# A change to a kernel

A Trainium2 kernel in Tile for eight cores. Each change is traced through the code before it is run; then its result is given, and at the end why.

## The inputs

From the reference program:

~~~python
kernel_name = 'mk_xattn_ffn_d1_seqx_r4_842b16'
~~~

The reference program's inputs, by name, type and shape, before any split over the cores:

~~~text
x: bfloat16 [8, 512, 256]
ctx_1024: bfloat16 [8, 512, 256]
L0_xattn_wq: bfloat16 [256, 256]
L0_xattn_bq: bfloat16 [256]
L0_xattn_wk: bfloat16 [256, 256]
L0_xattn_bk: bfloat16 [256]
L0_xattn_wv: bfloat16 [256, 256]
L0_xattn_bv: bfloat16 [256]
L0_xattn_wo: bfloat16 [256, 256]
L0_xattn_bo: bfloat16 [256]
L0_ffn_Wg: bfloat16 [256, 8]
L0_ffn_bg: bfloat16 [8]
L0_ffn_W1: bfloat16 [8, 256, 512]
L0_ffn_b1: bfloat16 [8, 512]
L0_ffn_W2: bfloat16 [8, 512, 256]
L0_ffn_b2: bfloat16 [8, 256]
~~~

## The kernel

This version passes the check below. Lines that stand in the diff are not repeated here, as marked.

~~~python
import ml_dtypes
import numpy as np
import concourse.bass as bass
import concourse.tile as tile
from concourse import mybir
BF = mybir.dt.bfloat16
F32 = mybir.dt.float32
# ... lines 8 to 122 stand in the diff
                for o in range(2):
                    nc.tensor.transpose(pt[:, kb, o * 128 : (o + 1) * 128], w_sb[k][:, o, kb * 128 : (kb + 1) * 128], ident)
            if k in "qk":
                o_ap, i_ap = dst[:, :, :, 0:16], pt[:].rearrange("p k (h d) -> p k h d", d=16)
            else:
                o_ap, i_ap = dst[:], pt[:]
            if eng is nc.scalar:
# ... lines 130 to 163 stand in the diff
                for kb in range(2):
                    nc.tensor.matmul(p_[:, ti, :], lhsT=ctxT[:, kb, t * 128 : (t + 1) * 128], rhs=wvT[:, kb, :], start=kb == 0, stop=kb == 1)
            nc.vector.tensor_tensor(
                out=vaug[:, 2 * t2 : 2 * t2 + 2, :, 0:16],
                in0=p_[:].rearrange("p t (h d) -> p t h d", d=16),
# ... lines 169 to 193 stand in the diff
            for qb in range(4):
                for g in range(4):
                    for j in range(4):
                        p_ = psM((128, T))
                        nc.tensor.matmul(
                            p_[:], lhsT=qT[32 * j : 32 * j + 32, g, qb * 128 : (qb + 1) * 128],
                            rhs=kT[32 * j : 32 * j + 32, g, :], start=True, stop=True,
                        )
                        nc.vector.tensor_reduce(out=mneg[:, qb, j, g : g + 1], in_=p_[:], axis=AX.X, op=ALU.max)
            nc.vector.tensor_scalar(out=mnb[:], in0=mneg[:], scalar1=-1.0, scalar2=None, op0=ALU.mult)
            for j in range(4):
                p_ = psM((4, T), BF)
                for qb in range(4):
                    nc.tensor.transpose(p_[:, qb * 128 : (qb + 1) * 128], mnb[:, qb, j, :], ident)
                mT = wk.tile([4, T], BF, name="mT")
# ... lines 209 to 346 stand in the diff
~~~

## The check

Each version is built for the chip and then run in the instruction-level simulator with its race detector on. The run must end, and the outputs must be finite and agree with the reference within bounds. A version can fail by a data race, a semaphore race, a deadlock, NaN or inf, wrong values, a read of memory that it has not written, or a refusal by the build. The simulator fills memory that was never written with NaN and refuses most reads of bytes that still belong to an earlier tile. Tile gives a tile its slot at its first write; tiles of one tag take their slots in the order in which the code first writes them, while other ready work may be reordered; a deadlock over slots is found when the kernel is built.

## Change 1, to the kernel above

~~~diff
--- before.py
+++ after.py
@@ -8,115 +8,114 @@
 ACT = mybir.ActivationFunctionType
 ALU = mybir.AluOpType
 AX = mybir.AxisListType
+ET = mybir.EngineType
 NH, DH, D, T, E, HID = 16, 16, 256, 512, 8, 512
-NCH = 2
-QC = T // NCH
-NQB = QC // 128
+NC = 4
 SAFE = 64.0
 def input_shard_spec():
     ax = ("core_a", "core_b", "hbm")
     return {"x": (ax, None, None), "ctx_1024": (ax, None, None)}
 def _consts():
-    c = np.zeros((128, 128 + 64), np.float32)
+    c = np.zeros((128, 128 + 128 + 128), np.float32)
     c[:, :128] = np.eye(128)
-    for g in range(4):
-        for j in range(4):
-            c[32 * j : 32 * j + 16, 128 + g * 16 + 4 * g + j] = 1.0
+    for j in range(4):
+        c[32 * j + 16, 128 + 32 * j : 128 + 32 * j + 32] = 1.0
+        for g in range(4):
+            c[32 * j : 32 * j + 16, 256 + 32 * g + j] = 1.0
     return c.astype(ml_dtypes.bfloat16)
 def kernel(tc: tile.TileContext, ins: dict, outs: list) -> None:
     nc = tc.nc
     out = outs[0]
     consts_d = nc.inline_tensor(_consts(), name="kconsts")
     nc.scalar.preload_act_table_set("natural_log_exp_and_others")
+    gd = [nc.dram_tensor(f"gdram{c}", [E, 128], BF) for c in range(NC)]
     with (
         tc.sbuf_pool(name="res", bufs=1) as res,
         tc.sbuf_pool(name="pt", bufs=6) as ptp,
         tc.sbuf_pool(name="wk", bufs=2) as wk,
         tc.psum_pool(name="ps", bufs=2) as ps,
+        tc.manual_schedule(engines={ET.PE, ET.Activation}),
     ):
         def psS(dt=F32, shape=(128, 2, 512)):
-            return ps.tile(list(shape), dt, tag="s", name="s")
+            return ps.tile(list(shape), dt, tag="s", name="s", bufs=3)
         def psM(shape, dt=F32):
-            return ps.tile(list(shape), dt, tag="m", name="m")
+            return ps.tile(list(shape), dt, tag="m", name="m", bufs=2)
         x_sb = res.tile([128, 4, D], BF, name="x_sb")
         ctx_sb = res.tile([128, 4, D], BF, name="ctx_sb")
         w_sb = {k: res.tile([128, 2, D], BF, name="w_" + k) for k in "qkvo"}
-        cst = res.tile([128, 192], BF, name="cst")
+        cst = res.tile([128, 384], BF, name="cst")
         b1r = res.tile([32, 128], BF, name="b1r")
         bqr = res.tile([4, 128], BF, name="bqr")
         bkr = res.tile([4, 128], BF, name="bkr")
         bv_bc = res.tile([128, D], BF, name="bv_bc")
-        bo_bc = res.tile([128, D], BF, name="bo_bc")
         bg_bc = res.tile([128, E], BF, name="bg_bc")
         wg_sb = res.tile([128, 2, E], BF, name="wg_sb")
-        b2_sb = res.tile([E, D], BF, name="b2_sb")
+        b2_sb = res.tile([128, D], BF, name="b2_sb")
         w1_sb = res.tile([128, 2 * E, HID], BF, name="w1_sb")
         w2_sb = res.tile([128, 4 * E, D], BF, name="w2_sb")
-        ident = cst[:, 0:128]
-        nc.sync.dma_start(out=ctx_sb[:], in_=ins["ctx_1024"][0].rearrange("(t p) d -> p t d", p=128))
-        nc.scalar.dma_start(out=x_sb[:], in_=ins["x"][0].rearrange("(t p) d -> p t d", p=128))
-        nc.gpsimd.dma_start(out=cst[:], in_=consts_d[:, :])
+        wqT = res.tile([128, 2, NH, 32], BF, name="wqT")
+        wkT = res.tile([128, 2, NH, 32], BF, name="wkT")
+        wvT = res.tile([128, 2, D], BF, name="wvT")
+        wop = res.tile([128, 2, NH, 32], BF, name="wop")
+        woT = res.tile([128, 4, D], BF, name="woT")
+        vaug = res.tile([128, 4, NH, 32], BF, name="vaug")
+        qT = res.tile([128, 4, T], BF, name="qT")
+        kT = res.tile([128, 4, T], BF, name="kT")
+        ident, sel, blk = cst[:, 0:128], cst[:, 128:256], cst[:, 256:384]
+        xv = ins["x"][0].rearrange("(t p) d -> p t d", p=128)
         def wload(eng, k):
             eng.dma_start(out=w_sb[k][:], in_=ins["L0_xattn_w" + k].rearrange("(o p) i -> p o i", p=128))
-        wload(nc.sync, "k")
-        wload(nc.scalar, "q")
-        wload(nc.sync, "v")
         nc.gpsimd.memset(bqr[:], 0.0)
         nc.gpsimd.memset(bkr[:], 0.0)
         nc.gpsimd.memset(bkr[:].rearrange("g (j d) -> g j d", d=32)[:, :, 16:17], 1.0)
+        nc.scalar.dma_start(out=x_sb[:, 0:1, :], in_=xv[:, 0:1, :])
+        nc.sync.dma_start(out=cst[:], in_=consts_d[:, :])
+        nc.sync.dma_start(out=ctx_sb[:], in_=ins["ctx_1024"][0].rearrange("(t p) d -> p t d", p=128))
+        wload(nc.scalar, "k")
+        wload(nc.sync, "q")
         nc.gpsimd.dma_start(out=bqr[:].rearrange("g (j d) -> g j d", d=32)[:, :, 0:16], in_=ins["L0_xattn_bq"].rearrange("(g j d) -> g j d", g=4, j=4))
         nc.gpsimd.dma_start(out=bkr[:].rearrange("g (j d) -> g j d", d=32)[:, :, 0:16], in_=ins["L0_xattn_bk"].rearrange("(g j d) -> g j d", g=4, j=4))
+        wload(nc.scalar, "v")
+        nc.sync.dma_start(out=x_sb[:, 1:4, :], in_=xv[:, 1:4, :])
+        nc.gpsimd.dma_start(out=bv_bc[:], in_=ins["L0_xattn_bv"][:].partition_broadcast(128))
         nc.sync.dma_start(out=b1r[:], in_=ins["L0_ffn_b1"].rearrange("e (h p) -> (e h) p", p=128))
-        nc.gpsimd.dma_start(out=bv_bc[:], in_=ins["L0_xattn_bv"][:].partition_broadcast(128))
         wload(nc.sync, "o")
-        nc.gpsimd.dma_start(out=bo_bc[:], in_=ins["L0_xattn_bo"][:].partition_broadcast(128))
         nc.gpsimd.dma_start(out=bg_bc[:], in_=ins["L0_ffn_bg"][:].partition_broadcast(128))
         nc.sync.dma_start(out=wg_sb[:], in_=ins["L0_ffn_Wg"].rearrange("(k p) e -> p k e", p=128))
-        nc.sync.dma_start(out=b2_sb[:], in_=ins["L0_ffn_b2"][:, :])
         w1v = ins["L0_ffn_W1"].rearrange("e (k p) h -> p (e k) h", p=128)
         w2v = ins["L0_ffn_W2"].rearrange("e (h p) d -> p (e h) d", p=128)
         for i in range(2):
             nc.sync.dma_start(out=w1_sb[:, 8 * i : 8 * i + 8, :], in_=w1v[:, 8 * i : 8 * i + 8, :])
+        for i in range(2):
             nc.sync.dma_start(out=w2_sb[:, 16 * i : 16 * i + 16, :], in_=w2v[:, 16 * i : 16 * i + 16, :])
-        wqT = res.tile([128, 2, NH, 32], BF, name="wqT")
-        wkT = res.tile([128, 2, NH, 32], BF, name="wkT")
-        wvT = res.tile([128, 2, D], BF, name="wvT")
-        woT = res.tile([128, 2, D], BF, name="woT")
-        vaug = res.tile([128, 4, NH, 17], BF, name="vaug")
-        nc.gpsimd.memset(wkT[:], 0.0)
+        cpw = res.tile([128, 8], F32, name="cpw")
+        cex = res.tile([128, 8], F32, name="cex")
+        iot = res.tile([128, E], F32, name="iot")
+        onec = res.tile([128, 1], BF, name="onec")
+        gTs = res.tile([128, NC, 128], BF, name="gTs")
+        gpad = res.tile([128, NC, 128], BF, name="gpad")
+        nc.vector.memset(wkT[:], 0.0)
+        nc.vector.memset(cpw[:], -0.5)
         nc.gpsimd.memset(wqT[:], 0.0)
-        nc.gpsimd.memset(vaug[:, :, :, 16:17], 1.0)
-        def layernorm(src, nb, tagp):
-            st = wk.tile([128, nb, 6], F32, name="st" + tagp)
-            mv = wk.tile([128, nb, 2], F32, name="mv" + tagp)
-            rs = wk.tile([128, nb], F32, name="rs" + tagp)
-            xn = wk.tile([128, nb, D], BF, name="xn" + tagp)
-            for b in range(nb):
-                nc.vector.bn_stats(out=st[:, b, :], in_=src[:, b, :])
-            for b in range(nb):
-                nc.vector.bn_aggr(out=mv[:, b, :], in_=st[:, b, :])
-            ve = wk.tile([128, nb], F32, name="ve" + tagp)
-            nc.vector.tensor_scalar(out=ve[:], in0=mv[:, :, 1], scalar1=1e-5, scalar2=None, op0=ALU.add)
-            nc.scalar.activation(out=rs[:], in_=ve[:], func=ACT.Ln)
-            nc.scalar.activation(out=rs[:], in_=rs[:], func=ACT.Exp, scale=-0.5)
-            for b in range(nb):
-                nc.vector.tensor_scalar(
-                    out=xn[:, b, :], in0=src[:, b, :], scalar1=mv[:, b, 0:1], scalar2=rs[:, b : b + 1],
-                    op0=ALU.subtract, op1=ALU.mult,
-                )
-            return xn
-        def transpose_tok(src, nb, eng, name, pool):
-            dst = pool.tile([128, 2, nb * 128], BF, name=name)
-            pt = psM((128, 2, nb * 128), BF)
-            for k in range(2):
-                for b in range(nb):
-                    nc.tensor.transpose(pt[:, k, b * 128 : (b + 1) * 128], src[:, b, k * 128 : (k + 1) * 128], ident)
-            if eng is nc.scalar:
-                nc.scalar.copy(out=dst[:], in_=pt[:])
-            else:
-                nc.vector.tensor_copy(out=dst[:], in_=pt[:])
-            return dst
-        ctxT = transpose_tok(ctx_sb, 4, nc.scalar, "ctxT", res)
+        nc.gpsimd.memset(vaug[:, :, :, 16:32], 1.0)
+        nc.gpsimd.memset(wop[:], 0.0)
+        nc.gpsimd.memset(cex[:], float(np.e))
+        nc.gpsimd.memset(b2_sb[:], 0.0)
+        nc.gpsimd.memset(gpad[:], 0.0)
+        nc.gpsimd.memset(onec[:], 1.0)
+        for e in range(E):
+            nc.gpsimd.memset(iot[:, e : e + 1], float(e))
+        nc.sync.dma_start(out=b2_sb[0:E, :], in_=ins["L0_ffn_b2"][:, :])
+        def ln_rows(src, dst, tg):
+            st = wk.tile([128, 6], F32, name="st" + tg)
+            mv = wk.tile([128, 2], F32, name="mv" + tg)
+            ve = wk.tile([128, 1], F32, name="ve" + tg)
+            rs = wk.tile([128, 1], F32, name="rs" + tg)
+            nc.vector.bn_stats(out=st[:], in_=src)
+            nc.vector.bn_aggr(out=mv[:], in_=st[:])
+            nc.vector.tensor_scalar(out=ve[:], in0=mv[:, 1:2], scalar1=1e-5, scalar2=None, op0=ALU.add)
+            nc.gpsimd.tensor_tensor(out=rs[:], in0=ve[:], in1=cpw[:, 0:1], op=ALU.pow)
+            nc.vector.tensor_scalar(out=dst, in0=src, scalar1=mv[:, 0:1], scalar2=rs[:, 0:1], op0=ALU.subtract, op1=ALU.mult)
         def wtrans(k, dst, eng):
             pt = psM((128, 2, D), BF)
             for kb in range(2):
@@ -130,34 +129,35 @@
                 nc.scalar.copy(out=o_ap, in_=i_ap)
             else:
                 nc.vector.tensor_copy(out=o_ap, in_=i_ap)
-        wtrans("k", wkT, nc.scalar)
-        xn = layernorm(x_sb, 4, "1")
-        wtrans("q", wqT, nc.scalar)
-        wtrans("v", wvT, nc.scalar)
-        bpt = psM((128, 40), BF)
-        nc.tensor.transpose(bpt[:, 0:32], b1r[:], ident[0:32, 0:32])
-        nc.tensor.transpose(bpt[:, 32:36], bqr[:], ident[0:4, 0:4])
-        nc.tensor.transpose(bpt[:, 36:40], bkr[:], ident[0:4, 0:4])
+        xn = res.tile([128, 4, D], BF, name="xn")
+        xnT = res.tile([128, 2, T], BF, name="xnT")
+        ctxT = res.tile([128, 2, T], BF, name="ctxT")
         bT = res.tile([128, 40], F32, name="bT")
-        nc.vector.tensor_copy(out=bT[:], in_=bpt[:])
-        xnT = transpose_tok(xn, 4, nc.vector, "xnT", res)
-        qT = res.tile([128, 4, T], BF, name="qT")
-        kT = res.tile([128, 4, T], BF, name="kT")
-        def qkproj(wT, src, dst, boff):
-            wv_ = wT[:].rearrange("p k h d -> p k (h d)")
-            for g2 in range(2):
-                p_ = psS()
-                for gi in range(2):
-                    g = 2 * g2 + gi
-                    for kb in range(2):
-                        nc.tensor.matmul(p_[:, gi, :], lhsT=wv_[:, kb, g * 128 : (g + 1) * 128], rhs=src[:, kb, :], start=kb == 0, stop=kb == 1)
-                    if gi == 0:
-                        nc.vector.tensor_scalar(out=dst[:, g, :], in0=p_[:, gi, :], scalar1=bT[:, boff + g : boff + g + 1], scalar2=None, op0=ALU.add)
-                    else:
-                        nc.scalar.activation(out=dst[:, g, :], in_=p_[:, gi, :], func=ACT.Identity, bias=bT[:, boff + g : boff + g + 1])
-        qkproj(wkT, ctxT, kT, 36)
-        qkproj(wqT, xnT, qT, 32)
-        for t2 in range(2):
+        wqv = wqT[:].rearrange("p k h d -> p k (h d)")
+        wkv = wkT[:].rearrange("p k h d -> p k (h d)")
+        def q_trans(c):
+            pt = psM((128, 2, 128), BF)
+            for k in range(2):
+                nc.tensor.transpose(pt[:, k, :], xn[:, c, k * 128 : (k + 1) * 128], ident)
+            nc.vector.tensor_copy(out=xnT[:, :, c * 128 : (c + 1) * 128], in_=pt[:])
+        def q_proj(c):
+            p_ = psM((128, 4, 128))
+            for g in range(4):
+                for kb in range(2):
+                    nc.tensor.matmul(p_[:, g, :], lhsT=wqv[:, kb, g * 128 : (g + 1) * 128], rhs=xnT[:, kb, c * 128 : (c + 1) * 128], start=kb == 0, stop=kb == 1)
+            nc.vector.tensor_tensor(
+                out=qT[:, :, c * 128 : (c + 1) * 128], in0=p_[:],
+                in1=bT[:, 32:36].rearrange("p (g o) -> p g o", o=1).to_broadcast([128, 4, 128]), op=ALU.add,
+            )
+        def k_proj(g, eng):
+            p_ = psM((128, T))
+            for kb in range(2):
+                nc.tensor.matmul(p_[:], lhsT=wkv[:, kb, g * 128 : (g + 1) * 128], rhs=ctxT[:, kb, :], start=kb == 0, stop=kb == 1)
+            if eng is nc.vector:
+                nc.vector.tensor_scalar(out=kT[:, g, :], in0=p_[:], scalar1=bT[:, 36 + g : 37 + g], scalar2=None, op0=ALU.add)
+            else:
+                nc.scalar.activation(out=kT[:, g, :], in_=p_[:], func=ACT.Identity, bias=bT[:, 36 + g : 37 + g])
+        def v_proj(t2):
             p_ = psM((128, 2, D))
             for ti in range(2):
                 t = 2 * t2 + ti
@@ -169,25 +169,207 @@
                 in1=bv_bc[:].rearrange("p (o h d) -> p o h d", o=1, d=16).to_broadcast([128, 2, NH, DH]),
                 op=ALU.add,
             )
-        wtrans("o", woT, nc.vector)
+        def bias_trans():
+            bpt = psM((128, 40), BF)
+            nc.tensor.transpose(bpt[:, 32:36], bqr[:], ident[0:4, 0:4])
+            nc.tensor.transpose(bpt[:, 36:40], bkr[:], ident[0:4, 0:4])
+            nc.tensor.transpose(bpt[:, 0:32], b1r[:], ident[0:32, 0:32])
+            nc.vector.tensor_copy(out=bT[:], in_=bpt[:])
+        def wo_prep():
+            for o in range(2):
+                pt = psM((128, 4, 128), BF)
+                for g in range(4):
+                    nc.tensor.transpose(pt[:, g, :], wop[:, o, 4 * g : 4 * g + 4, :].rearrange("p h d -> p (h d)"), ident)
+                nc.vector.tensor_copy(out=woT[:, :, o * 128 : (o + 1) * 128], in_=pt[:])
+            nc.sync.dma_start(out=woT[16:17, 0, :], in_=ins["L0_xattn_bo"].rearrange("(o d) -> o d", o=1))
+        def S(i):
+            c, g = divmod(i, 4)
+            ss = [psS(), psS()]
+            for kb in range(4):
+                for j in range(4):
+                    nc.tensor.matmul(
+                        ss[j // 2][:, j % 2, kb * 128 : (kb + 1) * 128],
+                        lhsT=kT[32 * j : 32 * j + 32, g, kb * 128 : (kb + 1) * 128],
+                        rhs=qT[32 * j : 32 * j + 32, g, c * 128 : (c + 1) * 128],
+                        start=True, stop=True,
+                    )
+            return ss
+        def EXP(s_):
+            pt = ptp.tile([128, 2, 4, 128], BF, name="pt")
+            nc.scalar.activation(out=pt[:].rearrange("p a b q -> p a (b q)"), in_=s_[:], func=ACT.Exp, scale=0.25)
+            return pt
+        U = [res.tile([128, 4, 128], BF, name=f"U{c}") for c in range(NC)]
+        def PV(i, pts):
+            c, g = divmod(i, 4)
+            pv = psM((128, 128))
+            for kb in range(4):
+                for j in range(4):
+                    nc.tensor.matmul(
+                        pv[32 * j : 32 * j + 32, :], lhsT=vaug[:, kb, 4 * g + j, :], rhs=pts[j // 2][:, j % 2, kb, :],
+                        start=kb == 0, stop=kb == 3,
+                    )
+            nc.vector.tensor_copy(out=U[c][:, g, :], in_=pv[:])
+        x1 = [res.tile([128, D], F32, name=f"x1_{c}") for c in range(NC)]
+        xn2T = [res.tile([128, 2, 128], BF, name=f"xn2T{c}") for c in range(NC)]
+        ha = [res.tile([128, E, 4, 128], BF, name=f"ha{c}") for c in range(NC)]
+        G = [res.tile([128, E, 128], BF, name=f"G{c}") for c in range(NC)]
+        attnT = [res.tile([128, 4, 128], BF, name=f"attnT{c}") for c in range(NC)]
+        xn2 = [res.tile([128, D], BF, name=f"xn2_{c}") for c in range(NC)]
+        def ch_sel(c):
+            z = psM((128, 512))
+            nc.tensor.matmul(z[:], lhsT=sel, rhs=U[c][:].rearrange("p g q -> p (g q)"), start=True, stop=True)
+            rz = wk.tile([128, 512], BF, name="rz")
+            with nc.allow_low_precision("softmax scale"):
+                nc.vector.reciprocal(out=rz[:], in_=z[:])
+            nc.vector.tensor_tensor(out=attnT[c][:].rearrange("p g q -> p (g q)"), in0=U[c][:].rearrange("p g q -> p (g q)"), in1=rz[:], op=ALU.mult)
+        def ch_out(c):
+            p_ = psM((128, D))
+            for g in range(4):
+                nc.tensor.matmul(p_[:], lhsT=attnT[c][:, g, :], rhs=woT[:, g, :], start=g == 0, stop=g == 3)
+            nc.vector.tensor_tensor(out=x1[c][:], in0=p_[:], in1=x_sb[:, c, :], op=ALU.add)
+            ln_rows(x1[c][:], xn2[c][:], "2")
+        def ch_tr(c):
+            pt = psM((128, 2, 128), BF)
+            for k in range(2):
+                nc.tensor.transpose(pt[:, k, :], xn2[c][:, k * 128 : (k + 1) * 128], ident)
+            nc.vector.tensor_copy(out=xn2T[c][:], in_=pt[:])
+        def ch_lg(c):
+            lg = psM((128, E))
+            for kb in range(2):
+                nc.tensor.matmul(lg[:], lhsT=xn2T[c][:, kb, :], rhs=wg_sb[:, kb, :], start=kb == 0, stop=kb == 1)
+            z = wk.tile([128, E], F32, name="z")
+            nc.vector.tensor_tensor(out=z[:], in0=lg[:], in1=bg_bc[:], op=ALU.add)
+            m8 = wk.tile([128, 8], F32, name="m8")
+            ix = wk.tile([128, 8], mybir.dt.uint32, name="ix")
+            nc.vector.max(out=m8[:], in_=z[:])
+            nc.vector.max_index(out=ix[:], in_max=m8[:], in_values=z[:])
+            P = nc.gpsimd
+            zs = wk.tile([128, E], F32, name="zs")
+            P.tensor_scalar(out=zs[:], in0=z[:], scalar1=m8[:, 0:1], scalar2=0.2, op0=ALU.subtract, op1=ALU.mult)
+            pr = wk.tile([128, E], F32, name="pr")
+            P.tensor_tensor(out=pr[:], in0=cex[:], in1=zs[:], op=ALU.pow)
+            ixf = wk.tile([128, 2], F32, name="ixf")
+            P.tensor_copy(out=ixf[:], in_=ix[:, 0:2])
+            mk = wk.tile([128, E], F32, name="mk")
+            mk2 = wk.tile([128, E], F32, name="mk2")
+            P.tensor_scalar(out=mk[:], in0=iot[:], scalar1=ixf[:, 0:1], scalar2=None, op0=ALU.is_equal)
+            P.tensor_scalar(out=mk2[:], in0=iot[:], scalar1=ixf[:, 1:2], scalar2=None, op0=ALU.is_equal)
+            P.tensor_tensor(out=mk[:], in0=mk[:], in1=mk2[:], op=ALU.add)
+            ssum = wk.tile([128, 1], F32, name="ssum")
+            nc.vector.tensor_reduce(out=ssum[:], in_=pr[:], axis=AX.X, op=ALU.add)
+            pm = wk.tile([128, E], F32, name="pm")
+            P.tensor_tensor(out=pm[:], in0=pr[:], in1=mk[:], op=ALU.mult)
+            den = wk.tile([128, 1], F32, name="den")
+            nc.vector.tensor_reduce(out=den[:], in_=pm[:], axis=AX.X, op=ALU.add)
+            nc.vector.scalar_tensor_tensor(out=den[:], in0=ssum[:], scalar=1e-9, in1=den[:], op0=ALU.mult, op1=ALU.add)
+            nc.vector.reciprocal(out=den[:], in_=den[:])
+            nc.vector.tensor_scalar(out=gpad[:, c, 0:E], in0=pm[:], scalar1=den[:, 0:1], scalar2=None, op0=ALU.mult)
+        def ch_gt(c):
+            gp = psM((128, 128), BF)
+            nc.tensor.transpose(gp[:], gpad[:, c, :], ident)
+            nc.vector.tensor_copy(out=gTs[:, c, :], in_=gp[:])
+            nc.sync.dma_start(out=gd[c][:, :], in_=gTs[0:E, c, :])
+            nc.sync.dma_start(out=G[c][:], in_=gd[c][:, :].partition_broadcast(128))
+        def w1_unit(c, e, pool):
+            hp = pool((128, 4, 128)) if pool is psM else psS()[:, 0, :].rearrange("p (h q) -> p h q", h=4)
+            for hb in range(4):
+                for kb in range(2):
+                    nc.tensor.matmul(hp[:, hb, :], lhsT=w1_sb[:, 2 * e + kb, hb * 128 : (hb + 1) * 128], rhs=xn2T[c][:, kb, :], start=kb == 0, stop=kb == 1)
+            nc.vector.tensor_tensor(
+                out=ha[c][:, e], in0=hp[:] if pool is psM else hp,
+                in1=bT[:, 4 * e : 4 * e + 4].rearrange("p (h o) -> p h o", o=1).to_broadcast([128, 4, 128]), op=ALU.add,
+            )
         sq = res.tile([128, 2, 4, T], BF, name="sq")
-        nc.gpsimd.tensor_tensor(out=sq[:, 0], in0=qT[:], in1=qT[:], op=ALU.mult)
-        nc.vector.tensor_tensor(out=sq[:, 1], in0=kT[:], in1=kT[:], op=ALU.mult)
-        n2 = psS()
-        for i in range(2):
+        def guard_sq():
+            nc.gpsimd.tensor_tensor(out=sq[:, 1], in0=kT[:], in1=kT[:], op=ALU.mult)
+            nc.gpsimd.tensor_tensor(out=sq[:, 0], in0=qT[:], in1=qT[:], op=ALU.mult)
+        mxt = res.tile([128, 2], F32, name="mxt")
+        def guard_n2(i):
+            n2 = psM((128, T))
             for g in range(4):
-                nc.tensor.matmul(n2[0:16, i, :], lhsT=cst[:, 128 + 16 * g : 144 + 16 * g], rhs=sq[:, i, g, :], start=g == 0, stop=g == 3)
-        mx = res.tile([16, 2], F32, name="mx")
-        nc.vector.tensor_reduce(out=mx[:], in_=n2[0:16], axis=AX.X, op=ALU.max)
-        fl = res.tile([16, 1], BF, name="fl")
-        nc.vector.tensor_scalar(out=fl[:], in0=mx[:, 0:1], scalar1=mx[:, 1:2], scalar2=float((4 * SAFE) ** 2), op0=ALU.mult, op1=ALU.is_gt)
-        ones = res.tile([16, 1], BF, name="ones")
-        nc.vector.memset(ones[:], 1.0)
-        fp = psM((1, 1))
-        nc.tensor.matmul(fp[:], lhsT=fl[:], rhs=ones[:], start=True, stop=True)
+                nc.tensor.matmul(n2[32 * g : 32 * g + 32, :], lhsT=blk[:, 32 * g : 32 * g + 32], rhs=sq[:, i, g, :], start=True, stop=True)
+            nc.vector.tensor_reduce(out=mxt[:, i : i + 1], in_=n2[:], axis=AX.X, op=ALU.max)
         fi = res.tile([1, 1], mybir.dt.int32, name="fi")
-        nc.vector.tensor_copy(out=fi[:], in_=fp[:])
-        flag = nc.values_load(fi[0:1, 0:1], min_val=0, max_val=16)
+        def guard_flag():
+            fl = res.tile([128, 1], BF, name="fl")
+            nc.vector.tensor_scalar(out=fl[:], in0=mxt[:, 0:1], scalar1=mxt[:, 1:2], scalar2=float((4 * SAFE) ** 2), op0=ALU.mult, op1=ALU.is_gt)
+            fp = psM((1, 1))
+            nc.tensor.matmul(fp[:], lhsT=fl[:], rhs=onec[:], start=True, stop=True)
+            nc.vector.tensor_copy(out=fi[:], in_=fp[:])
+        wtrans("k", wkT, nc.scalar)
+        for t2 in range(2):
+            pt = psS(BF, (128, 2, 256))
+            for k in range(2):
+                for b in range(2):
+                    nc.tensor.transpose(pt[:, k, b * 128 : (b + 1) * 128], ctx_sb[:, 2 * t2 + b, k * 128 : (k + 1) * 128], ident)
+            if t2 == 0:
+                nc.scalar.copy(out=ctxT[:, :, 0:256], in_=pt[:])
+            else:
+                nc.vector.tensor_copy(out=ctxT[:, :, 256:512], in_=pt[:])
+        ln_rows(x_sb[:, 0, :], xn[:, 0, :], "1")
+        wtrans("q", wqT, nc.scalar)
+        bias_trans()
+        q_trans(0)
+        k_proj(0, nc.scalar)
+        q_proj(0)
+        nxt = S(0)
+        wtrans("v", wvT, nc.vector)
+        k_proj(1, nc.vector)
+        for c in range(1, 4):
+            ln_rows(x_sb[:, c, :], xn[:, c, :], "1")
+        nc.gpsimd.tensor_copy(out=wop[:, :, :, 0:16], in_=w_sb["o"][:].rearrange("p o (h d) -> p o h d", d=16))
+        body = {}
+        def at(i, *fs):
+            body.setdefault(i, []).extend(fs)
+        at(0, lambda: v_proj(0), lambda: v_proj(1), lambda: k_proj(2, nc.vector))
+        at(1, lambda: k_proj(3, nc.vector), lambda: q_trans(1))
+        at(2, lambda: q_proj(1), lambda: q_trans(2))
+        at(3, lambda: q_proj(2), lambda: q_trans(3), lambda: q_proj(3))
+        at(4, lambda: wo_prep())
+        at(6, lambda: guard_n2(1))
+        at(9, lambda: guard_n2(0))
+        at(10, lambda: guard_flag())
+        spec = []
+        def att(i, *fs):
+            spec.append((i, fs))
+        for c in range(3):
+            b = 4 * c + 4
+            att(b, lambda c=c: ch_sel(c))
+            att(b + 1, lambda c=c: ch_out(c))
+            att(b + 3, lambda c=c: ch_tr(c), lambda c=c: ch_lg(c))
+            att(b + 5, lambda c=c: ch_gt(c))
+        w1s = {}
+        order = [(c, e) for c in range(4) for e in range(8)]
+        n_in = 0
+        for b in range(7, 16):
+            w1s[b] = order[n_in : n_in + 2]
+            n_in += 2
+        def attention(nxt, fillers):
+            prev = None
+            for i in range(16):
+                p0 = EXP(nxt[0])
+                n2 = S(i + 1) if i < 15 else None
+                p1 = EXP(nxt[1])
+                w = list(w1s.get(i, []))
+                if prev is not None:
+                    PV(i - 1, prev)
+                if fillers:
+                    for f in body.get(i, []):
+                        f()
+                if w:
+                    w1_unit(*w[0], psM)
+                for b, fs in spec:
+                    if b == i:
+                        for f in fs:
+                            f()
+                for ce in w[1:]:
+                    w1_unit(*ce, psM)
+                if i == 4 and fillers:
+                    guard_sq()
+                prev, nxt = (p0, p1), n2
+            PV(15, prev)
+        attention(nxt, True)
+        flag = nc.values_load(fi[0:1, 0:1], min_val=0, max_val=128)
         with tc.If(flag > 0):
             mneg = res.tile([128, 4, 4, 4], F32, name="mneg")
             mnb = res.tile([128, 4, 4, 4], BF, name="mnb")
@@ -209,138 +391,60 @@
                 nc.vector.tensor_copy(out=mT[:], in_=p_[:])
                 for g in range(4):
                     nc.sync.dma_start(out=qT[32 * j + 16 : 32 * j + 17, g, :], in_=mT[g : g + 1, :])
-        xb = res.tile([128, 4, D], F32, name="xb")
-        nc.gpsimd.tensor_tensor(out=xb[:], in0=x_sb[:], in1=bo_bc[:].rearrange("p (o d) -> p o d", o=1).to_broadcast([128, 4, D]), op=ALU.add)
-        x1s, xn2Ts, gates = [], [], []
-        for c in range(NCH):
-            attn = wk.tile([128, NQB, D], BF, name="attn")
-            for h8 in range(2):
-                pv = ps.tile([128, NQB, 8, 17], F32, tag="pv", name="pv")
-                for hp4 in range(4):
-                    hp = 4 * h8 + hp4
-                    g, j0 = hp // 2, 2 * (hp % 2)
-                    pts = []
-                    for u in range(2):
-                        s_ = psS()
-                        for kk in range(2):
-                            kb = 2 * u + kk
-                            for hi in range(2):
-                                r = 32 * (j0 + hi)
-                                nc.tensor.matmul(
-                                    s_[:, hi, kk * QC : (kk + 1) * QC],
-                                    lhsT=kT[r : r + 32, g, kb * 128 : (kb + 1) * 128],
-                                    rhs=qT[r : r + 32, g, c * QC : (c + 1) * QC],
-                                    start=True, stop=True,
-                                )
-                        pt = ptp.tile([128, 2, 2, QC], BF, name="pt")
-                        nc.scalar.activation(out=pt[:].rearrange("p a b q -> p a (b q)"), in_=s_[:], func=ACT.Exp, scale=0.25)
-                        pts.append(pt)
-                    for hi in range(2):
-                        hh = 2 * hp4 + hi
-                        for qb in range(NQB):
-                            for kb in range(4):
-                                nc.tensor.matmul(
-                                    pv[:, qb, hh, :],
-                                    lhsT=pts[kb // 2][:, hi, kb % 2, qb * 128 : (qb + 1) * 128],
-                                    rhs=vaug[:, kb, 8 * h8 + hh, :],
-                                    start=kb == 0, stop=kb == 3,
-                                )
-                rc = wk.tile([128, NQB, 8], F32, name="rc")
-                nc.vector.reciprocal(out=rc[:], in_=pv[:, :, :, 16])
-                nc.vector.tensor_tensor(
-                    out=attn[:].rearrange("p b (h d) -> p b h d", d=16)[:, :, 8 * h8 : 8 * h8 + 8, :],
-                    in0=pv[:, :, :, 0:16],
-                    in1=rc[:].rearrange("p b (h o) -> p b h o", o=1).to_broadcast([128, NQB, 8, 16]),
-                    op=ALU.mult,
+            attention(S(0), False)
+        rest = order[n_in:]
+        done = 0
+        rg = [list(range(8))]
+        every = [res.tile([128, 8, D], BF, name=f"every{c}") for c in range(NC)]
+        mine = [res.tile([128, D], BF, name=f"mine{c}") for c in range(NC)]
+        def gelu(c, e2):
+            hT = ptp.tile([128, 2, 4, 128], BF, name="hT")
+            nc.scalar.activation(out=hT[:].rearrange("p a b q -> p (a b q)"), in_=ha[c][:, 2 * e2 : 2 * e2 + 2].rearrange("p a b q -> p (a b q)"), func=ACT.Gelu)
+            hg = ptp.tile([128, 2, 4, 128], BF, name="hg")
+            for a in range(2):
+                eng = nc.gpsimd if (a == 1 and e2 % 4 != 3) else nc.vector
+                eng.tensor_tensor(
+                    out=hg[:, a], in0=hT[:, a],
+                    in1=G[c][:, 2 * e2 + a, :].rearrange("p (o q) -> p o q", o=1).to_broadcast([128, 4, 128]), op=ALU.mult,
                 )
-            attnT = transpose_tok(attn, NQB, nc.vector, "attnT", wk)
-            p_ = psM((128, NQB, D))
-            for qb in range(NQB):
-                for cb in range(2):
-                    nc.tensor.matmul(p_[:, qb, :], lhsT=attnT[:, cb, qb * 128 : (qb + 1) * 128], rhs=woT[:, cb, :], start=cb == 0, stop=cb == 1)
-            x1 = res.tile([128, NQB, D], F32, name=f"x1_{c}")
-            nc.vector.tensor_tensor(out=x1[:], in0=p_[:], in1=xb[:, c * NQB : (c + 1) * NQB, :], op=ALU.add)
-            xn2 = layernorm(x1, NQB, "2")
-            xn2T = transpose_tok(xn2, NQB, nc.vector, f"xn2T_{c}", res)
-            lg = psM((128, NQB, E))
-            for qb in range(NQB):
-                for kb in range(2):
-                    nc.tensor.matmul(lg[:, qb, :], lhsT=xn2T[:, kb, qb * 128 : (qb + 1) * 128], rhs=wg_sb[:, kb, :], start=kb == 0, stop=kb == 1)
-            z = wk.tile([128, NQB, E], F32, name="z")
-            nc.vector.tensor_tensor(out=z[:], in0=lg[:], in1=bg_bc[:].rearrange("p (o e) -> p o e", o=1).to_broadcast([128, NQB, E]), op=ALU.add)
-            m8 = wk.tile([128, NQB, 8], F32, name="m8")
-            ix = wk.tile([128, NQB, 8], mybir.dt.uint32, name="ix")
-            for qb in range(NQB):
-                nc.vector.max(out=m8[:, qb, :], in_=z[:, qb, :])
-                nc.vector.max_index(out=ix[:, qb, :], in_max=m8[:, qb, :], in_values=z[:, qb, :])
-            zs = wk.tile([128, NQB, E], F32, name="zs")
-            nc.vector.tensor_tensor(out=zs[:], in0=z[:], in1=m8[:, :, 0:1].to_broadcast([128, NQB, E]), op=ALU.subtract)
-            pr = wk.tile([128, NQB, E], F32, name="pr")
-            nc.scalar.activation(out=pr[:], in_=zs[:], func=ACT.Exp, scale=0.2)
-            ssum = wk.tile([128, NQB], F32, name="ssum")
-            nc.vector.tensor_reduce(out=ssum[:], in_=pr[:], axis=AX.X, op=ALU.add)
-            ixf = wk.tile([128, NQB, 2], F32, name="ixf")
-            nc.vector.tensor_copy(out=ixf[:], in_=ix[:, :, 0:2])
-            mk = wk.tile([128, NQB, E], F32, name="mk")
-            mk2 = wk.tile([128, NQB, E], F32, name="mk2")
-            if c == 0:
-                iot = res.tile([128, E], F32, name="iot")
-                for e in range(E):
-                    nc.gpsimd.memset(iot[:, e : e + 1], float(e))
-            iob = iot[:].rearrange("p (o e) -> p o e", o=1).to_broadcast([128, NQB, E])
-            nc.vector.tensor_tensor(out=mk[:], in0=iob, in1=ixf[:, :, 0:1].to_broadcast([128, NQB, E]), op=ALU.is_equal)
-            nc.vector.tensor_tensor(out=mk2[:], in0=iob, in1=ixf[:, :, 1:2].to_broadcast([128, NQB, E]), op=ALU.is_equal)
-            nc.vector.tensor_tensor(out=mk[:], in0=mk[:], in1=mk2[:], op=ALU.add)
-            nc.vector.tensor_tensor(out=pr[:], in0=pr[:], in1=mk[:], op=ALU.mult)
-            den = wk.tile([128, NQB], F32, name="den")
-            nc.vector.tensor_reduce(out=den[:], in_=pr[:], axis=AX.X, op=ALU.add)
-            nc.vector.scalar_tensor_tensor(out=den[:], in0=ssum[:], scalar=1e-9, in1=den[:], op0=ALU.mult, op1=ALU.add)
-            nc.vector.reciprocal(out=den[:], in_=den[:])
-            gt = res.tile([128, NQB, E], F32, name=f"gt_{c}")
-            nc.vector.tensor_tensor(out=gt[:], in0=pr[:], in1=den[:].rearrange("p (b o) -> p b o", o=1).to_broadcast([128, NQB, E]), op=ALU.mult)
-            gb = wk.tile([128, NQB, E], BF, name="gb")
-            nc.vector.tensor_copy(out=gb[:], in_=gt[:])
-            gp = psM((E, NQB * 128), BF)
-            for qb in range(NQB):
-                nc.tensor.transpose(gp[:, qb * 128 : (qb + 1) * 128], gb[:, qb, :], ident)
-            gT = wk.tile([E, NQB * 128], BF, name="gT")
-            nc.vector.tensor_copy(out=gT[:], in_=gp[:])
-            b2p = psM((128, NQB, D))
-            for qb in range(NQB):
-                nc.tensor.matmul(b2p[:, qb, :], lhsT=gT[:, qb * 128 : (qb + 1) * 128], rhs=b2_sb[:], start=True, stop=True)
-            nc.vector.tensor_tensor(out=x1[:], in0=b2p[:], in1=x1[:], op=ALU.add)
-            x1s.append(x1)
-            xn2Ts.append(xn2T)
-            gates.append(gt)
-        rg = [list(range(8))]
-        for c in range(NCH):
-            x1, xn2T, gt = x1s[c], xn2Ts[c], gates[c]
-            mine = res.tile([128, NQB, D], BF, name=f"mine{c}")
-            for e in range(E):
-                hps = ps.tile([128, 4, QC], F32, tag="s", name="s")
+            return hg
+        ys = {}
+        def w2(c, e2, hg):
+            if e2 == 0:
+                ys[c] = psS()[:, 0, 0:D]
+                nc.tensor.matmul(ys[c], lhsT=gTs[:, c, :], rhs=b2_sb[:], start=True, stop=False)
+            for a in range(2):
                 for hb in range(4):
-                    for kb in range(2):
-                        nc.tensor.matmul(hps[:, hb, :], lhsT=w1_sb[:, 2 * e + kb, hb * 128 : (hb + 1) * 128], rhs=xn2T[:, kb, :], start=kb == 0, stop=kb == 1)
-                ha = wk.tile([128, 4, QC], BF, name="ha")
-                nc.vector.tensor_tensor(
-                    out=ha[:], in0=hps[:], in1=bT[:, 4 * e : 4 * e + 4].rearrange("p (h o) -> p h o", o=1).to_broadcast([128, 4, QC]), op=ALU.add
-                )
-                hT = wk.tile([128, 4, QC], BF, name="hT")
-                nc.scalar.activation(out=hT[:], in_=ha[:], func=ACT.Gelu)
-                yp = psM((128, NQB, D))
-                for qb in range(NQB):
-                    for hb in range(4):
-                        nc.tensor.matmul(yp[:, qb, :], lhsT=hT[:, hb, qb * 128 : (qb + 1) * 128], rhs=w2_sb[:, 4 * e + hb, :], start=hb == 0, stop=hb == 3)
-                dst = mine if e == E - 1 else x1
-                for qb in range(NQB):
-                    nc.vector.scalar_tensor_tensor(out=dst[:, qb, :], in0=yp[:, qb, :], scalar=gt[:, qb, e : e + 1], in1=x1[:, qb, :], op0=ALU.mult, op1=ALU.add)
-            every = res.tile([128, 8, NQB * D], BF, name=f"every{c}")
-            with tc.collective(replica_groups=rg, shared_outs=[every[:]], sems=1) as cc:
+                    nc.tensor.matmul(ys[c], lhsT=hg[:, a, hb, :], rhs=w2_sb[:, 4 * (2 * e2 + a) + hb, :], start=False, stop=(e2 == 3 and a == 1 and hb == 3))
+        def fin(c):
+            nc.vector.tensor_tensor(out=mine[c][:], in0=ys[c], in1=x1[c][:], op=ALU.add)
+            with tc.collective(replica_groups=rg, shared_outs=[every[c][:]], sems=1) as cc:
                 (recv,) = cc.sems
-                inc = cc.remote_dma_broadcast_einops(every[:], mine[:].rearrange("p b d -> p (b d)"), remote_sem=recv, repeat="R p f -> S p R f")
-                cc.wait_inc(recv, inc, acquire=[every[:]])
-            ov = out.rearrange("r (c b p) d -> c b p r d", c=NCH, b=NQB)
-            ev = every[:].rearrange("p r (b d) -> p r b d", d=D)
-            for b in range(NQB):
-                eng = nc.sync if b % 2 == 0 else nc.scalar
-                eng.dma_start(out=ov[c, b], in_=ev[:, :, b, :])
+                inc = cc.remote_dma_broadcast_einops(every[c][:], mine[c][:], remote_sem=recv, repeat="R p f -> S p R f")
+                cc.wait_inc(recv, inc, acquire=[every[c][:]])
+            nc.sync.dma_start(out=out[:, c * 128 : (c + 1) * 128, :].rearrange("r p d -> p r d"), in_=every[c][:])
+        hgs = {(c, e2): gelu(c, e2) for c in range(2) for e2 in range(0)}
+        rest2 = [x for x in rest if x[0] == 2]
+        rest3 = [x for x in rest if x[0] == 3]
+        w1_unit(*rest2[0], psM)
+        ch_sel(3)
+        for ce in rest2[1:2]:
+            w1_unit(*ce, psM)
+        ch_out(3)
+        for ce in rest2[2:6]:
+            w1_unit(*ce, psM)
+        ch_tr(3)
+        ch_lg(3)
+        seq = [(c, e2) for c in range(NC) for e2 in range(4)]
+        r3 = list(rest3)
+        for n, (c, e2) in enumerate(seq):
+            hg = gelu(c, e2)
+            w2(c, e2, hg)
+            if n == 2:
+                ch_gt(2)
+            if n >= 1 and r3:
+                w1_unit(*r3.pop(0), psM)
+            if n == 4:
+                ch_gt(3)
+            if e2 == 3:
+                fin(c)
~~~

### Trace

1. The hunks in order.
 - Constants: `_consts` widens to 384 columns (`ident`, `sel`, `blk`).
 - DRAM and pools: `gd` buffers appear, `tc.manual_schedule(engines={ET.PE, ET.Activation})` is opened, PSUM tag "s" gets 3 slots and "m" gets 2.
 - Loads and residents: loads are reordered; `wop`, `woT`, `vaug` are padded to 32 per head; `cpw`, `cex`, `gTs`, `gpad` are added, and `iot` moves up here.
 - Helpers: `ln_rows`, `q_trans`, `q_proj`, `k_proj`, `v_proj`, `wo_prep`.
 - Attention: `S`, `EXP`, `PV`, a 16-trip loop `attention` with fillers `body`, `spec`, `w1s`.
 - Gate: `ch_sel`, `ch_out`, `ch_tr`, `ch_lg`, `ch_gt`; then `w1_unit` into `ha`.
 - Guard: `guard_sq`, `guard_n2`, `guard_flag`, and the `tc.If` that reruns attention.
 - Tail: `gelu`, `w2`, `fin` with one collective per 128-row chunk.

2. PSUM space. Tag "s" is [128,2,512] fp32, 4096 bytes, two banks; three slots make six. Tag "m" tiles are at most 2048 bytes, one bank; two slots make two. Six plus two is eight, exactly the eight banks the Trainium skill gives. It fits.

3. SBUF space. Large residents: `w1_sb` and `w2_sb` 32768 together, `ha` 4 × 8192 = 32768, `every` 4 × 4096 = 16384, `G` 8192, `sq` 8192, the other residents about 59 KB. That is near 158 KB. Pool "pt" holds `pt`, `hT`, `hg`, each 6 × 2048, 36864. Pool "wk" is near 6 KB. The total is about 200,000 bytes against about 212,992 usable; the margin is above 5 KiB.

4. Do the row tiles of `S` collide? `ss[j // 2][:, j % 2, ...]`: the j%2 half is 512 fp32, one full bank, so j = 0..3 go to four different banks. Within one call of `S`, no two row groups share a bank. `PV` writes `pv[32*j : 32*j+32, :]` with K = 128: four column tiles in four quadrants, each with its own start flag, so interleaved groups do not clear one another.

5. Slot rotation of "s". `S(0)` holds two slots. Trip 0 emits `EXP(nxt[0])`, then `S(1)`, then `EXP(nxt[1])`. `S(1)` takes the free third slot and the one that EXP of `nxt[0]` releases. That EXP depends only on `S(0)`, so no cycle arises. `pt` needs at most four of six live buffers.

6. Does each `S(i+1)` find its operands? `S(1)` in trip 0 reads kT g = 1, from `k_proj(1, nc.vector)` before the loop. `S(2)` in trip 1 reads g = 2, from body 0. `S(3)` in trip 2 reads g = 3, from body 1. `S(4)` in trip 3 reads qT chunk 1, from body 2. `S(8)` and `S(12)` read chunks 2 and 3, from body 3. All are written earlier. `PV(0)` in trip 1 reads `vaug`, filled in body 0.

7. Softmax sum and output bias. `vaug[:, :, :, 16:32]` is 1, so row 32j+16 of U is the sum; `sel` broadcasts it. After the product with `rz`, row 16 is near 1, and `woT[16:17, 0, :]` holds bo, once. Rows 17..31 of woT come from the zeros of `wop`. The sum is right. `ch_sel(0)` in trip 4 comes after `PV(3)` in the same trip; `ch_out(0)` in trip 5 comes after `wo_prep` in trip 4.

8. Who writes `xn2T[c]` before `w1_unit` reads it? The only writer is `ch_tr(c)`: `nc.vector.tensor_copy(out=xn2T[c][:], in_=pt[:])`. It is registered by `att(b + 3, lambda c=c: ch_tr(c), ...)` with `b = 4 * c + 4`: trips 7, 11 and 15 for c = 0, 1, 2.

9. The reader's trips: `for b in range(7, 16): w1s[b] = order[n_in : n_in + 2]`. Thus trip 7 has (0,0),(0,1); trip 8 (0,2),(0,3); trip 11 (1,0),(1,1); trip 15 (2,0),(2,1). The first unit of each chunk falls in the very trip of its `ch_tr`.

10. Order inside a trip: after `PV` and `body` comes `if w: w1_unit(*w[0], psM)`; only then does `for b, fs in spec` run `ch_tr`; `w[1:]` follows. In trip 7 the matmuls of `w1_unit(0, 0)` with `rhs=xn2T[0][:, kb, :]` are therefore traced before any write of `xn2T[0]`.

11. Could something fill or reorder it? `xn2T` is made by `res.tile([128, 2, 128], BF, name=f"xn2T{c}")` with no memset. A dependency arises from the traced order, so the later copy is a write after this read and cannot feed it. PE is also held to program order by `manual_schedule`, so no schedule puts the transposes of `ch_tr(0)` ahead of these matmuls. The read meets bytes never written. Trips 11 and 15 repeat it for chunks 1 and 2. The read is on the straight path, outside `tc.If`.

12. The tail. `rest2` is (2,2)..(2,7), issued in slices 0:1, 1:2 and 2:6. `rest3`'s eight units go out in n = 1..8, before `gelu(3, 0)` at n = 12, and after `ch_tr(3)`. `ch_gt(2)` at n = 2 and `ch_gt(3)` at n = 4 come before `gelu(2, 0)` at n = 8. No fault in this order.

13. `gd[c]` is written and then read by two sync DMAs. The Trainium skill states that one queue does not order such a pair; a semaphore is needed. Whether the builder tracks a plain `nc.dram_tensor` is not shown by the printed lines, so this stays open. It also comes after trip 7 (first in trip 9).

14. Weighing. The read of `xn2T[0]` in trip 7 precedes its only writer on every schedule. If the builder let it through, the simulator would find unwritten NaN bytes in SBUF, a NaN that would only be the follow-on. A slot given at first write, here after the read, could make the builder stop on the same fault. The DRAM bounce is possible only and later. The forecast is a failure by a read of memory never written.

Verdict before the run: it reads memory that it has not written, or goes out of bounds (chance of passing: 4 in 100).

### Result

The version read memory that it had not written, or went out of bounds.

~~~text
concourse.bass_interp.WorkerFailure: Worker process crashed during simulation: 1 (exit code 1), 2 (exit code 1), 3 (exit code 1), 4 (exit code 1), 5 (exit code 1), 6 (exit code 1), 7 (exit code 1), 8 (exit code 1)
Worker 1 raised RuntimeError: Attempt to read data for sbuf tensor xn2T0_190 (id: 48) accessed memory that's uninitialized
(The other workers' errors are in this exception's `raised`, and on stderr.)
~~~

## Trying a fix

Steps 8 to 11 found it: the message's `xn2T0_190` is `xn2T[0]`, read in trip 7 by `w1_unit(0, 0)` before `ch_tr(0)`. Running `spec` ahead of every unit supplies the write, also in trips 11 and 15, and leaves `rest2` complete.

~~~diff
--- before.py
+++ after.py
@@ -357,11 +357,9 @@
                     for f in body.get(i, []):
                         f()
-                if w:
-                    w1_unit(*w[0], psM)
                 for b, fs in spec:
                     if b == i:
                         for f in fs:
                             f()
-                for ce in w[1:]:
+                for ce in w:
                     w1_unit(*ce, psM)
                 if i == 4 and fillers:
~~~

In trips 7, 11 and 15 `ch_tr` now precedes both units of its chunk, in the rerun too. Tile counts, sizes and the 32 units stay the same, and the two "m" slots are released by Vector copies that need no later PE work. The remaining risk is what the early stop hid: the `gd` bounce through DRAM from trip 9, the tail's collectives, and accuracy. The build already passed, which favours a pass. Chance of passing: 83 in 100.

The patched version passed the check.

The pass confirms the order and lets the run go past trip 7; the patched version was not run on a chip. The patch cures the fault but adds more order than needed: in trips 8, 9, 12 and 13 the first unit also moves behind `spec`, giving up its place before that PE work. The forecast's "released by Vector copies" is too narrow: `w1_unit` releases its slot by a Vector add, and `k_proj(0, nc.scalar)` by an activation.

## Why change 1 failed

The code's traced order decides the case: a tile must have its write traced before its read, since a later copy is only a write after that read. The check supplies the rest, by refusing memory never written. Before the change, `transpose_tok` wrote each `xn2T` before returning it, and the FFN loop came after the whole attention loop. On a chip, the matmul would consume whatever bytes SBUF held, and those would reach `ha` and the output.

The trace in hindsight. Steps 8 to 11 decided it. Step 13 left the DRAM bounce through `gd[c]` open; the patched version keeps it unchanged and passed, which settles it for the simulator only. Steps 2 and 3 hold: the build reached simulation, so space was no fault.

To carry over. When fillers are slotted into a software-pipelined loop by trip number, compare the producer's trip with the consumer's, and where they coincide, read the order of the statements inside that trip.
